# A change to a kernel

A Trainium2 kernel in raw Bass. Each change is traced through the code before it is run; then its result is given, and at the end why.

## The inputs

From the reference program:

~~~python
kernel_name = 'mk_macaron_d2_jaxref_r8_332c07'
~~~

The reference program's inputs, by name, type and shape:

~~~text
L0_attn_x: float32 [4, 1024, 128]
L0_attn_w_qkv: float32 [3072, 128]
L0_attn_w_out: float32 [128, 1024]
L0_attn_b_out: float32 [128]
L0_ffn_ln1_weight: float32 [128]
L0_ffn_ln1_bias: float32 [128]
L0_ffn_ln2_weight: float32 [128]
L0_ffn_ln2_bias: float32 [128]
L0_ffn_qkv_weight: float32 [192, 128]
L0_ffn_proj_weight: float32 [128, 128]
L0_ffn_router_weight: float32 [8, 128]
L0_ffn_moe_w1: float32 [8, 128, 256]
L0_ffn_moe_w2: float32 [8, 256, 128]
L1_attn_A: float32 [32, 32]
L1_attn_Bm: float32 [32, 128]
L1_attn_C: float32 [128, 32]
L1_attn_D: float32 [128, 128]
L1_attn_ln_w: float32 [128]
L1_attn_ln_b: float32 [128]
L1_attn_W1: float32 [512, 128]
L1_attn_b1: float32 [512]
L1_attn_W2: float32 [128, 512]
L1_attn_b2: float32 [128]
L1_ffn_w1: float32 [512, 128]
L1_ffn_b1: float32 [512]
L1_ffn_w2: float32 [128, 512]
L1_ffn_b2: float32 [128]
~~~

## The kernel

This version passes the check below. Parts that the changes do not touch are left out, as marked.

~~~python
import concourse.bass as bass
from concourse import mybir
from contextlib import ExitStack
F32 = mybir.dt.float32
F16 = mybir.dt.float16
U32 = mybir.dt.uint32
ALU = mybir.AluOpType
ACT = mybir.ActivationFunctionType
AX = mybir.AxisListType
NB, SEQ, D = 4, 1024, 128
GROUPS = SEQ // 128
EPS = 1e-5
# ... lines 13 to 21 left out
FC = 4
STATE = 32
def causal_moe_ffn(nc, S, tag, s_weights, weights_loaded, att, late_loads):
# ... lines 25 to 28 left out
    with ExitStack() as ctx:
# ... lines 30 to 50 left out
        after = sb("after", [128, NB, D])
# ... lines 52 to 73 left out
        def grp(t, g):
            return t[:, g, :, :]
# ... lines 76 to 84 left out
        sgn = att["big"][1][:, 8192:10240].bitcast(F32).rearrange("p (i c d) -> p i c d", i=2, c=FC)
        alpha = sb("alpha", [128, FC + 1])
# ... lines 87 to 94 left out
        with nc.Block() as block:
# ... lines 96 to 224 left out
            def _(pe):
# ... lines 226 to 290 left out
                def binarised():
                    pe.wait_ge(s_qkv, ONE + NB * GROUPS)
                    for i in range(2):
                        pe.wait_ge(s_bin, i + 1)
                        for c in range(FC):
# ... lines 296 to 333 left out
            def _(dve):
                def v_stats(g):
                    dve.wait_ge(S["x_loaded"][g], 16)
                    xg = grp(x, g)
# ... lines 338 to 343 left out
                def v_norm1(g, b):
                    dve.wait_ge(s_root, ONE + g + 1)
                    dve.wait_ge(s_turn1, ONE + g)
                    xg = grp(x, g)
# ... lines 348 to 446 left out
                def add_expert(g, b, e):
                    dve.wait_ge(s_down, ONE + EXPERTS * g + e + 1)
                    dve.wait_ge(s_add, ONE + EXPERTS * g + e)
                    xg = grp(x, g)
# ... lines 451 to 455 left out
                def residual(g):
                    xg = grp(x, g)
# ... lines 458 to 508 left out
                def binarise():
                    dve.wait_ge(*S["others_loaded"])
                    dve.tensor_reduce(alpha[:, 0:FC], b1, AX.X, ALU.add, apply_absolute_value=True)
                    dve.tensor_reduce(alpha[:, FC:FC + 1], b2, AX.XY, ALU.add, apply_absolute_value=True)
                    dve.drain()
                    dve.tensor_scalar(alpha[:, 0:FC], alpha[:, 0:FC], 1.0 / D, None, ALU.mult)
                    dve.tensor_scalar(alpha[:, FC:FC + 1], alpha[:, FC:FC + 1], 1.0 / (FC * 128), None, ALU.mult)
                    dve.drain()
                    dve.wait_ge(s_sign, 2)
                    for i, w in enumerate((b1, b2)):
                        for c in range(FC):
                            a = alpha[:, c:c + 1] if i == 0 else alpha[:, FC:FC + 1]
# ... lines 521 to 568 left out
def load_second_half(nc, ctx, A, S, load):
    load("bin1", [128, FC * D], A["bin1"])
    load("bin2", [128, FC * 128], A["bin2"])
# ... lines 572 to 575 left out
    load("mlp1", [128, FC * 128], A["mlp1"])
    load("mlp2", [128, FC * D], A["mlp2"])
    load("chunk_bias", [128, 2 * FC], A["chunk_bias"])
    load("rows", [128, 4, D], A["rows"].partition_broadcast(128))
def layouts_second_half(f):
    import numpy as np
    chunks_first = lambda w: w.reshape(FC, 128, -1).transpose(1, 0, 2).reshape(128, -1)
    return {
# ... lines 584 to 587 left out
        "chunk_bias": np.concatenate([f("L1_ffn_b1").reshape(FC, 128).T, f("L1_attn_b1").reshape(FC, 128).T], 1),
# ... lines 589 to 711 left out
def ffn_and_recurrence(nc, S, out, s_store, tag):
# ... lines 713 to 719 left out
    with ExitStack() as ctx:
# ... lines 721 to 732 left out
        after = sb("after", [128, NB, D])
# ... lines 734 to 752 left out
        h_pre = [sb(f"h_pre{c}", [128, 512]) for c in range(FC)]
        h_post = [sb(f"h_post{c}", [128, 512]) for c in range(FC)]
# ... lines 755 to 759 left out
        Z_AT = {1: (0,), 2: (1,), 3: (), 4: (), 5: (), 6: (2,), 7: (3, 4, 5, 6), 8: (7,)}
# ... lines 761 to 770 left out
        BIAS = {"a": 0, "r": FC, "z": 0}
# ... lines 772 to 788 left out
        def grp(g):
            return x[:, g, :, :]
        USE = {}
        EARLY = 4
        for g in range(-1, GROUPS + 1):
            e, r, a = ("e", g + 2), ("r", g - 1), ("a", g + 1)
            order = [("e", g + 1, range(EARLY if g + 1 in SOON else 0, CHUNKS))]
            if g == -1:
                order += [e + ((0, 1),), a + (range(FC),), e + ((2, 3),)]
            elif g == LATE:
                order += [(k, of, range(FC)) for k, of in (("z", 3), r, ("z", 4), ("z", 5), ("z", 6))]
            else:
                order += [r + (range(FC),), a + (range(FC),)]
                order += [("z", of, range(FC)) for of in Z_AT.get(g, ())]
                if g + 2 in SOON:
                    order += [e + (range(EARLY),)]
            for k, of, chunks in order:
                if 0 <= of < GROUPS:
                    for c in chunks:
# ... lines 808 to 830 left out
        with nc.Block() as block:
# ... lines 832 to 884 left out
            def _(pe):
# ... lines 886 to 904 left out
                def spend(ns):
                    if dense[0]:
                        return
                    spent[0] += ns
                    credit[0] += ns
                    if credit[0] >= quota[0] and scanned[0] < limit[0]:
                        step(quota[0] >= 360.0)
                        credit[0] = min(credit[0] - quota[0], quota[0])
                def hold(ns):
                    credit[0] -= ns
                def pause(n, stirred=False):
                    for _ in range(min(n, limit[0] - scanned[0])):
                        step(False)
                        if stirred:
                            stir(1, scan[1])
                limit, dense, spent = [0], [False], [0.0]
                def need(*key):
                    needed.setdefault(key, scanned[0])
                def turn_tiles(src, signal, bank, key):
                    for s in range(NB):
                        ins = nc.tensor.transpose(bank[:, s * 128:(s + 1) * 128], src[:, s, :], ident[:, :])
                        if s == NB - 1:
                            ins.then_inc(signal, 1)
                            issued[key] = scanned[0]
                        spend(150)
                def p_turn1(g):
                    pe.wait_ge(s_xn1, ONE + g + 1)
                    pe.wait_ge(s_qkv, ONE + NB * g)
                    turn_tiles(xn1, s_turn1, front, ("turn1", g))
                def p_qkv(g, s):
                    if s == 0:
                        need("turn1", g)
                        pe.wait_ge(s_ln1T, ONE + g + 1)
                    else:
                        need("qkv", g, s - 1)
                    pe.wait_ge(s_qkv, ONE + NB * g + s)
                    nc.tensor.matmul(front[:, 0:QKV], ln1T[:, s * 128:(s + 1) * 128], wqkv[:, :],
                                     start=True, stop=True).then_inc(s_q, 1)
                    issued["qkv", g, s] = scanned[0]
                    spend(680)
                def p_turn2(g, h):
                    pe.wait_ge(s_heads, ONE + g + 1)
                    pe.wait_ge(s_gshift, ONE + g)
                    if g == 0:
                        pe.wait_ge(s_qkv, ONE + 2 * NB)
                    if h >= 0:
                        pe.wait_ge(s_nT["r"], ONE + h + 1)
                    turn_tiles(pvs[:, 0:NB, :], s_turn2, turn, ("turn2", g))
                def p_proj(g):
                    need("turn2", g)
                    pe.wait_ge(s_headsT, ONE + g + 1)
                    for s in range(NB):
                        ins = nc.tensor.matmul(turn[:, s * 128:(s + 1) * 128], headsT[:, s * 128:(s + 1) * 128],
                                               wproj[:, :], start=True, stop=True)
                        if s == NB - 1:
                            ins.then_inc(s_proj, 1)
                        spend(245)
                def p_turn3(g):
                    pe.wait_ge(s_xn2, ONE + g + 1)
                    turn_tiles(xn2, s_turn3, turn, ("turn3", g))
                def p_router(g, s):
                    if s == 0:
                        need("turn3", g)
                        pe.wait_ge(s_x2T, ONE + g + 1)
                    ins = nc.tensor.matmul(turn[:, s * EXPERTS:(s + 1) * EXPERTS],
                                           x2T[g % 2][:, s * 128:(s + 1) * 128], wrouter[:, :],
                                           start=True, stop=True)
                    if s == NB - 1:
                        ins.then_inc(s_logit, 1)
                def up_product(k, g, c, weights, rhs):
                    u = USE[k, g, c]
                    if u >= 2:
                        need("h", u - 2, 0)
                        need("h", u - 2, 1)
                        pe.wait_ge(s_h, ONE + 2 * (u - 1))
                    for j in range(2):
                        half = slice(256 * j, 256 * (j + 1))
                        ins = nc.tensor.matmul(up[u % 2][:, half], weights, rhs[:, half],
                                               start=(j == 0), stop=True, skip_group_check=True)
                        if j == 1:
# ... lines 985 to 992 stand in the diff
                def e_down(g, e, routed=None):
                    u = USE["e", g, 2 * e + 1]
                    pe.wait_ge(s_add, ONE + EXPERTS * g + max(e - 1, 0))
                    if e == 1 and g >= 2:
                        pe.wait_ge(s_x["r"], ONE + g - 2)
                        pe.wait_ge(s_x["z"], ONE + z_before(g - 1))
                    for s in range(NB):
                        if s % 2 == 0:
                            need("h", u - 1, s // 2)
                            need("h", u, s // 2)
                            pe.wait_ge(s_h, ONE + 2 * u + s // 2 + 1)
                        for c in (2 * e, 2 * e + 1):
                            ins = nc.tensor.matmul(down[e % 2][:, s * 128:(s + 1) * 128],
                                                   hT[c % H_RING][:, s * 128:(s + 1) * 128],
                                                   w2[:, c * 128:(c + 1) * 128],
                                                   start=(c % 2 == 0), stop=(c % 2 == 1))
                            if s == NB - 1 and c == 2 * e + 1:
                                ins.then_inc(s_expert, 1)
                            spend(245)
                        if routed is not None:
                            p_router(routed, s)
                def p_turn(k, g):
                    pe.wait_ge(s_xn[k], ONE + g + 1)
                    turn_tiles(xn[k][g % 2], s_turn[k], turn_of(k, g), ("turn", k, g))
                def p_up(k, g, chunks=range(FC)):
                    pe.wait_ge(s_nT[k], ONE + g + 1)
                    for c in chunks:
                        up_product(k, g, c, W1[k][:, c * 128:(c + 1) * 128], nT[k][g % 2])
                def p_down(k, g, chunks):
                    for c in chunks:
                        u = USE[k, g, c]
                        if k == "r" and c == 0:
                            pe.wait_ge(s_add, ONE + EXPERTS * min(g + 3, GROUPS))
                            pe.wait_ge(s_x["z"], ONE + z_before(g + 1) - (g == GROUPS - 1))
                        if k == "z" and c == 0:
                            if odd(k, g):
                                pe.wait_ge(s_x["z"], ONE + FREE[g])
                            else:
                                pe.wait_ge(s_x["r"], ONE + r_before(g))
                        for s in range(NB):
                            if s % 2 == 0:
                                need("h", u, s // 2)
                                pe.wait_ge(s_h, ONE + 2 * u + s // 2 + 1)
                            ins = nc.tensor.matmul(misc(k, g)[:, s * 128:(s + 1) * 128],
                                                   hidden(k, g)[c][:, s * 128:(s + 1) * 128],
                                                   W2[k][:, c * 128:(c + 1) * 128], start=(c == 0 and s == 0),
                                                   stop=(c == FC - 1), skip_group_check=True)
                            if c == FC - 1 and s == NB - 1:
                                ins.then_inc(s_down[k], 1)
                            spend(245)
                def p_input(g):
                    pe.wait_ge(s_nT["p"], ONE + g + 1)
                    if g == 0:
                        pe.wait_ge(s_wide, ONE + 1)
                    nc.tensor.matmul(scan[g % 2][:, :], wideB[:, :], nT["p"][g % 2][:, :], start=True,
                                     stop=False, skip_group_check=True)
                    spend(900)
                def p_mix(g):
                    pe.wait_ge(s_tanh, ONE + 128 * (g + 1))
                    pe.wait_ge(s_gshift, ONE + min(g + 3, GROUPS))
                    for s in range(NB):
                        part = slice(128 * s, 128 * (s + 1))
                        nc.tensor.matmul(turn[:, part], state[g % 2][:, part], wideC[:, :],
                                         start=True, stop=False)
                        spend(200)
                        ins = nc.tensor.matmul(turn[:, part], nT["p"][g % 2][:, part], rnnD[:, :],
                                               start=False, stop=True)
                        if s == NB - 1:
                            ins.then_inc(s_out, 1)
                        spend(245)
                def experts(g, h):
                    back, ahead = g + 1 < GROUPS, g + 2 < GROUPS
                    dense[0] = True
                    if g not in SOON:
                        e_up(g, 0)
                    if ahead and g > 0:
                        p_turn1(g + 2)
                    if h >= 0:
                        p_mix(h)
                    if g not in SOON:
                        e_up(g, 1)
                    dense[0] = False
                    e_down(g, 0)
                    if g == 0:
                        p_turn1(g + 2)
                    for e in range(1, EXPERTS - 1):
                        e_up(g, e + 1)
                        if e <= 3 and ahead:
                            p_qkv(g + 2, e - 1)
                        if e == 5 and back:
                            p_turn3(g + 1)
                        e_down(g, e, g + 1 if e == 6 and back else None)
                        if e == 1 and h >= 0:
                            p_turn("r", h)
                        if e == 2 and back:
                            p_turn2(g + 1, h)
                        if e == 3 and ahead:
                            p_qkv(g + 2, 3)
                        if e == 3 and back:
                            p_proj(g + 1)
                    issued["exp", g + 2] = issued["gexp", g + 1] = scanned[0] - 2
                    needed["exp", g + 2] = needed["gexp", g + 1] = scanned[0]
                def second(G, h):
                    pre, post, later = G < GROUPS, h >= 0, Z_AT.get(G - 1, ())
                    if post:
                        if G + 1 < GROUPS:
                            hold(1400)
                        p_up("r", h, (0, 1))
                        hold(900)
                    if pre:
                        e_down(G, EXPERTS - 1)
                    if post:
                        p_up("r", h, (2, 3))
                        p_down("r", h, (0, 1, 2) if later else (0, 1))
                    else:
                        pause(10, G == 1)
                    if G == 0:
                        e_up(1, 0)
                        stir(10, scan[1])
                    if pre:
                        p_turn("a", G)
                    if G == 0:
                        stir(3, scan[1])
                    if post:
                        p_down("r", h, (3,) if later else (2,))
                    else:
                        pause(3, G == 1)
                    if pre:
                        p_up("a", G)
                        p_down("a", G, (0, 1))
                    else:
                        pause(10, G == 1)
                    for of in later:
                        if not pre:
                            stir(9, scan[0])
                            pe.wait_ge(s_sstats["z"], ONE + GROUPS)
                            stir(5, scan[0])
                        p_turn("z", of)
                        if not pre:
                            stir(3, scan[0])
                    if pre:
                        p_down("a", G, (2, 3))
                    else:
                        pause(3, G == 1)
                    for of in later:
# ... lines 1138 to 1146 stand in the diff
                        e_up(1, 1)
                        stir(10, scan[1])
                    if pre:
                        p_turn("p", G)
                    if G == 0:
                        stir(3, scan[1])
# ... lines 1153 to 1159 stand in the diff
                        p_input(G)
                def last_scanned(h, later):
                    dense[0] = True
                    p_turn("z", later[0])
# ... lines 1164 to 1171 stand in the diff
                    p_down("r", h, range(FC))
                    p_turn("z", later[2])
                    p_down("z", later[1], range(FC))
                    p_up("z", later[2])
                    p_turn("z", later[3])
                    p_down("z", later[2], range(FC))
                    p_up("z", later[3])
                    p_down("z", later[3], range(FC))
                def prologue():
                    p_turn2(0, -1)
                    stir(3, scan[1])
                    p_proj(0)
                    stir(10, scan[1])
                    pe.wait_ge(s_stats2, ONE + 1)
                    stir(6, scan[1])
                    p_turn3(0)
                    stir(3, scan[1])
                    for s in range(NB):
                        p_router(0, s)
                prologue()
                for g in range(-1, GROUPS + 1):
                    G, h = g + 1, g - 1
                    limit[0] = 128 * min(max(g + 1, 0), GROUPS)
                    credit[0] = 0.0
                    quota[0] = QUOTA[g]
                    if G < GROUPS:
                        experts(G, h)
                    elif h >= 0 and g != LATE:
                        p_mix(h)
                        stir(8, scan[0])
                        pe.wait_ge(s_sstats["r"], ONE + GROUPS)
                        stir(5, scan[0])
                        p_turn("r", h)
                        stir(3, scan[0])
                    if g == LATE:
                        last_scanned(h, Z_AT[LATE])
                    else:
                        second(G, h)
                    if DBG: print('BODY', g, 'spent', spent[0], 'left', limit[0] - scanned[0])
                    spent[0] = 0.0
                    pause(128)
            @block.scalar
            def _(act):
                done, limit = [0], [0]
                def tanhs(n):
                    while done[0] < n:
                        m = done[0]
                        g, t = divmod(m, 128)
                        b = g % 2
                        if t == 0 and g >= 2:
                            act.wait_ge(s_out, ONE + g - 1)
                        at = lambda tile: tile.rearrange("p (s t) -> p s t", t=128)[:, :, t]
                        act.wait_ge(s_step, ONE + m + 1)
                        nc.scalar.activation(at(state[b][0:STATE, :]), at(scan[b][0:STATE, :]),
                                             ACT.Tanh).then_inc(s_tanh, 1)
                        done[0] += 1
                def between(*key):
                    n = max(issued.get(key, 0) + 1, done[0] + 1)
                    tanhs(min(n, needed.get(key, n), limit[0]))
                    if DBG: print('ACT', key, 'issued', issued.get(key), 'needed', needed.get(key), 'slot', done[0])
                def halves(key, place):
                    for j in range(2):
                        if j == 0 or done[0] < needed.get(key, done[0]):
                            between(*key)
                        place(j, slice(256 * j, 256 * (j + 1)))
                def a_ln1T(g):
                    key = ("turn1", g)
                    between(*key)
                    act.wait_ge(s_turn1, ONE + g + 1)
                    act.wait_ge(s_q, ONE + NB * g)
                    nc.scalar.activation(ln1T[:, 0:256], front[:, 0:256], ACT.Identity, bias=lnb1[:, :],
                                         scale=lnw1[:, :])
                    between(*key)
                    nc.scalar.activation(ln1T[:, 256:512], front[:, 256:512], ACT.Identity, bias=lnb1[:, :],
                                         scale=lnw1[:, :]).then_inc(s_ln1T, 1)
                def a_qkv(g, s):
                    between("qkv", g, s)
                    if s == 0:
                        act.wait_ge(s_heads, ONE + max(g - 1, 0))
                    act.wait_ge(s_q, ONE + NB * g + s + 1)
# ... lines 1252 to 1288 left out
                def gelus(k, g):
                    for c in range(FC):
# ... lines 1291 to 1355 left out
            def _(dve):
# ... lines 1357 to 1409 left out
                def add_expert(g, e):
                    dve.wait_ge(s_expert, ONE + EXPERTS * g + e + 1)
                    dve.wait_ge(s_add, ONE + EXPERTS * g + e)
                    xg = grp(g)
# ... lines 1414 to 1418 left out
                def residual(g):
                    xg = grp(g)
                    dve.scalar_tensor_tensor(xg, after[:, :, :], 0.5, xg, ALU.mult, ALU.add)
                    dve.drain()
                def n_stats(k, g, src):
                    dve.drain()
                    for s in range(NB):
                        dve.bn_stats(sstats[k][:, s, :], src[:, s, :])
                    dve.drain()
                    for s in range(NB):
                        last = dve.bn_aggr(smv[k][:, s, :], sstats[k][:, s, :])
                    last.then_inc(s_sstats[k], 1)
                def n_norm(k, g, src):
                    dve.wait_ge(s_sroot[k], ONE + g + 1)
                    dve.wait_ge(s_turn[k], ONE + g)
                    for s in range(NB):
                        last = dve.tensor_scalar(xn[k][g % 2][:, s, :], src[:, s, :], smv[k][:, s, 0:1],
                                                 root[k][:, 1, s:s + 1], ALU.subtract, ALU.mult)
                    last.then_inc(s_xn[k], 1)
                def n_T(k, g):
                    dve.wait_ge(s_turn[k], ONE + g + 1)
                    if k in ("a", "r", "z") and g > 0:
                        dve.wait_ge(s_up, ONE + USE[k, g - 1, FC - 1] + 1)
                    if k == "r":
                        dve.tensor_scalar(nT[k][g % 2][:, :], turn_of(k, g)[:, :], S["lnw_rnn"], S["lnb_rnn"],
                                          ALU.mult, ALU.add).then_inc(s_nT[k], 1)
                    else:
                        dve.tensor_copy(nT[k][g % 2][:, :], turn_of(k, g)[:, :]).then_inc(s_nT[k], 1)
                def update_bin(k, g):
                    dve.wait_ge(s_down[k], ONE + g + 1)
                    dve.scalar_tensor_tensor(resid[:, :, :], misc(k, g)[:, :].rearrange("p (s d) -> p s d", d=D), 0.5,
                                             rows[:, 3, :].unsqueeze(1).broadcast_to([128, NB, D]), ALU.mult, ALU.add)
                    dve.drain()
                    dve.tensor_tensor(grp(g), grp(g), resid[:, :, :], ALU.add).then_inc(s_x[k], 1)
                def v_mix(g):
                    dve.wait_ge(s_out, ONE + g + 1)
                    dve.tensor_tensor(mixed[:, :, :], turn[:, :].rearrange("p (s d) -> p s d", d=D),
                                      xn["p"][g % 2][:, :, :], ALU.add)
                    n_stats("r", g, mixed)
                def v_resid(g):
                    y = xn["r"][0]
                    dve.drain()
                    dve.tensor_tensor(resid[:, :, :], y[:, :, :],
                                      rows[:, 0, :].unsqueeze(1).broadcast_to([128, NB, D]), ALU.mult)
                    dve.drain()
                    dve.tensor_tensor(resid[:, :, :], resid[:, :, :],
                                      rows[:, 1, :].unsqueeze(1).broadcast_to([128, NB, D]), ALU.add)
                    dve.drain()
                    dve.tensor_tensor(grp(g), grp(g), resid[:, :, :], ALU.add)
                    dve.drain()
                def update_mlp(g):
                    dve.wait_ge(s_down["r"], ONE + g + 1)
                    dve.tensor_tensor(grp(g), misc("r", g)[:, :].rearrange("p (s d) -> p s d", d=D), grp(g),
                                      ALU.add).then_inc(s_x["r"], 1)
                def experts(g, h):
                    back, ahead = g + 1 < GROUPS, g + 2 < GROUPS
                    for e in range(EXPERTS):
                        add_expert(g, e)
                        if e == 0 and back:
                            F.v_values(dve, g + 1)
                        if e == 0 and h >= 0:
                            n_norm("r", h, mixed)
                        if e == 1 and back:
                            F.v_heads(dve, g + 1)
                        if e == 1 and h >= 0:
                            n_T("r", h)
                        if e == 2 and h >= 0:
                            v_resid(h)
                        if e == 3 and back:
                            v_after(g + 1)
                        if e == 4 and back:
                            v_norm2(g + 1)
                        if e == 4 and ahead:
                            F.v_scores(dve, g + 2)
                            F.v_shift(dve, g + 2)
                        if e == 5 and back:
                            v_logits(g + 1)
                            residual(g + 1)
                def second(G, h):
                    pre, post, later = G < GROUPS, h >= 0, Z_AT.get(G - 1, ())
                    if pre:
                        n_stats("a", G, grp(G))
                        n_norm("a", G, grp(G))
                        n_T("a", G)
                    if later:
                        update_mlp(h)
                    for of in later:
                        n_stats("z", of, grp(of))
                    if G + 1 < GROUPS:
                        v_weights(G + 1)
                    for of in later:
                        n_norm("z", of, grp(of))
                        n_T("z", of)
                    if G + 3 < GROUPS:
                        F.v_stats(dve, G + 3)
                    if pre:
                        update_bin("a", G)
                        n_stats("p", G, grp(G))
                        n_norm("p", G, grp(G))
                        n_T("p", G)
                    if post and not later:
                        update_mlp(h)
                    if G + 3 < GROUPS:
                        F.v_norm1(dve, G + 3)
                    if G == LATE:
                        normed(Z_AT[LATE][0])
                    for of in later:
                        update_bin("z", of)
                def normed(of):
                    n_stats("z", of, grp(of))
                    n_norm("z", of, grp(of))
# ... lines 1530 to 1547 stand in the diff
                    dve.drain()
                    update_bin("z", later[3])
                for half in state:
                    last = dve.memset(half[:, :], 0.0)
                last.then_inc(s_zero, 1)
                F.v_scores(dve, 1)
                F.v_shift(dve, 1)
                v_after(0)
                F.v_stats(dve, 2)
                v_norm2(0)
                residual(0)
                v_logits(0)
                F.v_norm1(dve, 2)
                v_weights(0)
                for g in range(-1, GROUPS + 1):
                    G, h = g + 1, g - 1
                    if g == LATE:
                        last_scanned(h, Z_AT[g])
                        continue
                    if h >= 0:
                        v_mix(h)
                    if G < GROUPS:
                        experts(G, h)
                    elif h >= 0:
                        n_norm("r", h, mixed)
                        n_T("r", h)
                        v_resid(h)
                    second(G, h)
DBG = False
QUOTA = {-1: 0.0, 0: 395.0, 1: 428.0, 2: 428.0, 3: 385.0, 4: 385.0, 5: 365.0, 6: 385.0, 7: 430.0, 8: 0.0}
HEADS, HD, BLK, LEVELS = 16, 64, 16, 5
HH = HEADS // 2
FINE = SEQ // BLK
NBLK = [FINE // 2 ** (l + 1) for l in range(1, LEVELS + 1)]
BASE = [FINE + sum(NBLK[:l]) for l in range(LEVELS)]
QBLK = 96
assert BASE[-1] + NBLK[-1] == QBLK - 1
COLS = [SEQ // 2 ** l for l in range(LEVELS + 1)]
COL0 = [sum(COLS[:l]) for l in range(LEVELS + 1)]
X_UP, M_UP, A_UP, N_UP, Y_UP, DEN_UP = 16.0, 16.0, 256.0, 256.0, 64.0, 64.0
ATT_EPS = 1e-8
MASK0 = -3e38
LEAST = 1e-20
LOW = 32
def attention_layouts(f):
    import numpy as np
    w = f("L0_attn_w_qkv").reshape(3, HEADS, HD, D).transpose(0, 2, 1, 3).reshape(3, HD, HEADS * D)
    p = np.arange(128)
    head, i = p // BLK, p % BLK
    sel = np.zeros((128, 2, BLK, HEADS), np.float16)
    for half in range(2):
        sel[p, half, i, head + HH * half] = 1
    selT = sel.transpose(3, 1, 2, 0).reshape(HEADS, -1)
    own = np.zeros((128, 2, HEADS), np.float32)
    for half in range(2):
        own[p, half, head + HH * half] = 1
    return {
        "att_wq": w[0], "att_wk": w[1], "att_wv": w[2],
        "att_wo": f("L0_attn_w_out").T.reshape(HEADS, HD, D).transpose(1, 0, 2).reshape(HD, HEADS * D),
        "att_bias": f("L0_attn_b_out").reshape(1, D),
        "att_sel": sel.reshape(128, -1), "att_selT": np.concatenate([selT, np.zeros((LOW - HEADS, selT.shape[1]), np.float16), selT]),
        "att_own": own.reshape(128, -1),
        "att_mask": np.where(np.arange(BLK)[None, :] > i[:, None], MASK0, 0.0).astype(np.float32),
    }
def load_attention(nc, ctx, A, S, load):
    load("att_sel", [128, 2 * BLK * HEADS], A["att_sel"], F16)
    load("att_selT", [128, 2 * BLK * 128], A["att_selT"], F16, rows=LOW + HEADS)
    load("att_mask", [128, BLK], A["att_mask"])
    load("att_bias", [128, 1, D], A["att_bias"].partition_broadcast(128))
ATT_W = ("att_wq", "att_wk", "att_wv", "att_wo")
def attention_memory(nc, ctx, A, S, load):
    att = {n: ctx.enter_context(nc.sbuf_tensor("att_" + n, [128, HEADS * D], F16)) for n in ("Nhi", "Nlo")}
    att["Mhi"], att["Mlo"] = (S["att_M"][:, i * HEADS * D:(i + 1) * HEADS * D] for i in range(2))
    att["undo"] = ctx.enter_context(nc.sbuf_tensor("att_undo", [128, 4], F32))
    att["big"] = [S["att_big0"], ctx.enter_context(nc.sbuf_tensor("att_big1", [128, 2 * 32 * HEADS * BLK], F16))]
    att["values"] = ctx.enter_context(nc.sbuf_tensor("att_values", [128, QBLK // 2, 2, D], F16))
    for i, n in enumerate(ATT_W):
        att[n] = att["big"][0][0:HD, 4096 * i:4096 * (i + 1)].bitcast(F32)
        load(att[n], A[n])
    S_own = ctx.enter_context(nc.sbuf_tensor("att_own", [128, 2 * HEADS], F32))
# ... lines 1628 to 2308 left out
        S = {"x": sb("x_all", [128, GROUPS, NB, D])}
# ... lines 2310 to 2422 left out
~~~

## The check

Each version is built for the chip and then run in the instruction-level simulator with its race detector on. The run must end, and the outputs must be finite and agree with the reference within bounds. A version can fail by a data race, a semaphore race, a deadlock, NaN or inf, wrong values, a read of memory that it has not written, or a refusal by the build. The simulator fills memory that was never written with NaN and refuses most reads of bytes that still belong to an earlier tile.

## Change 1, to the kernel above

~~~diff
--- before.py
+++ after.py
@@ -985,8 +985,8 @@
                             ins.then_inc(s_up, 1)
                             issued["h", u, 0] = issued["h", u, 1] = scanned[0]
                         spend(470)
-                def e_up(g, e):
-                    for c in (2 * e, 2 * e + 1):
+                def e_up(g, e, chunks=(0, 1)):
+                    for c in (2 * e + i for i in chunks):
                         if c == 0:
                             pe.wait_ge(s_x2T, ONE + g + 1)
                         up_product("e", g, c, w1[:, c * 128:(c + 1) * 128], x2T[g % 2])
@@ -1138,9 +1138,11 @@
                         p_up("z", of)
                         p_down("z", of, (0, 1))
                     if post and not later:
-                        e_up(G + 1, 0)
+                        e_up(G + 1, 0, (0,))
+                        hold(900)
+                        e_up(G + 1, 0, (1,))
                         p_down("r", h, (3,))
-                        e_up(G + 1, 1)
+                        e_up(G + 1, 1, (0,))
                     if not post:
                         pause(14, G == 1)
                     if G == 0:
@@ -1153,7 +1155,7 @@
                     for of in later:
                         p_down("z", of, (2, 3))
                     if post and not later:
-                        pause(2)
+                        e_up(G + 1, 1, (1,))
                     if not post:
                         pause(3, G == 1)
                     if pre:
@@ -1164,8 +1166,9 @@
                     p_mix(h)
                     dense[0] = False
                     p_up("z", later[0])
+                    p_down("z", later[0], (0, 1))
                     p_turn("r", h)
-                    p_down("z", later[0], range(FC))
+                    p_down("z", later[0], (2, 3))
                     p_turn("z", later[1])
                     p_up("r", h)
                     p_up("z", later[1])
@@ -1530,18 +1533,20 @@
                 def last_scanned(h, later):
                     n_T("z", later[0])
                     v_mix(h)
-                    normed(later[1])
+                    n_stats("z", later[1], grp(later[1]))
                     n_norm("r", h, mixed)
+                    n_norm("z", later[1], grp(later[1]))
                     n_T("r", h)
+                    n_stats("z", later[2], grp(later[2]))
                     v_resid(h)
+                    n_T("z", later[1])
+                    n_norm("z", later[2], grp(later[2]))
                     update_bin("z", later[0])
-                    n_T("z", later[1])
-                    normed(later[2])
+                    n_T("z", later[2])
                     update_mlp(h)
                     n_stats("z", later[3], grp(later[3]))
-                    n_T("z", later[2])
+                    n_norm("z", later[3], grp(later[3]))
                     update_bin("z", later[1])
-                    n_norm("z", later[3], grp(later[3]))
                     n_T("z", later[3])
                     dve.drain()
                     update_bin("z", later[2])
~~~

### Trace

**Step 1. The diff, hunk by hunk.**
- Hunk 1: `e_up` gains `chunks=(0, 1)`; the chunk index becomes `2 * e + i`. It touches `up[u % 2]`, `w1`, `x2T[g % 2]`, `s_up`, `s_h`.
- Hunk 2: in `second`, for `post and not later`, the early expert chunks are split, with `hold(900)` after the first. The order is 0, 1, `p_down("r", h, (3,))`, 2.
- Hunk 3: chunk 3 replaces `pause(2)`, so it now follows `p_turn("p", G)`.
- Hunk 4: PE `last_scanned`: `p_down` of `later[0]` is split (0, 1) / (2, 3) around `p_turn("r", h)`.
- Hunk 5: DVE `last_scanned` reorders `n_stats`, `n_norm`, `n_T`, `update_bin` and `update_mlp`. It touches `smv`, `root`, `xn`, `nT`, `resid`, `x` and the misc and turn banks.

**Step 2. Does `e_up` still issue the same chunks in the order that `USE` numbers them?**
The default gives (2e, 2e+1), as before. The split calls give c = 0, 1, 2, 3. `if c == 0: pe.wait_ge(s_x2T, ...)` is still met in the first call. In the `USE` loop the order is r, a, z, then `e + (range(EARLY),)` with EARLY = 4.

The branch needs h >= 0 and an empty `Z_AT`, so g = 3, 4, 5 (7 is LATE, 8 has a z). G+1 is then 5, 6, 7. No r, a or z up product lies between chunk 2 and chunk 3, because `p_turn`, which stands there, does not use `up`. The numbering holds, and `pe.wait_ge(s_h, ONE + 2 * (u - 1))` still protects the bank.

**Step 3. Can chunk 3 behind `p_turn("p", G)` close a cycle?**
`p_turn("p")` waits for `s_xn["p"]`. That comes from `n_norm("p", G, ...)`, which waits for `s_sroot["p"]`. DVE before it needs `update_bin("a", G)`, hence `s_down["a"]`, and `p_down("a", G, (2, 3))` is issued earlier on PE.

Neither DVE wait names an expert chunk of G+1. A remaining link is the scalar queue: if it placed the gelu of chunk 3 ahead of work that `n_norm("p", G, ...)` still needs, PE and ACT would wait on each other. Those ACT lines are left out. Chunks 0 to 2 are still issued before the turn, so only chunk 3 is exposed. No printed line closes a cycle, and this stays a residual risk.

**Step 4. Do the scan credits break?**
`hold` only lowers `credit`. Steps not taken by `pause(2)` are taken by `spend(470)` or by the final `pause(128)`, and `limit` bounds both. ACT takes tanhs up to `min(n, needed.get(key, n), limit[0])`, so the recorded points shift with the PE trace.

**Step 5. `last_scanned` on PE, with LATE = 7, h = 6, later = 3, 4, 5, 6.**
`Z_AT[7]` is the only four-entry row. `p_down("z", 3, (0, 1))` now precedes `p_turn("r", 6)`. It needs the gelus of z3, from `p_up("z", 3)` just before, and either `s_x["z"]` at `FREE[3]` or `s_x["r"]` at `r_before(3)`; the definitions are left out. In the `USE` order z3 stands before r6, so earlier updates should suffice.

Could the split accumulation share a bank with the turn of r? The older order ran `p_turn("r")`, then the down products of z3, with no wait for `s_nT["r"]`. One shared bank would already have let a matmul race `n_T("r")`. The banks must therefore differ, and `start=(c == 0 and s == 0)` in one cannot be undone by the other's transposes.

**Step 6. DVE order by hand, against PE.**
The new order is T z3; v_mix 6; stats z4; norm r; norm z4; T r; stats z5; v_resid; T z4; norm z5; update z3; T z5; update_mlp; stats z6; norm z6; update z4; T z6.
- norm r and norm z4: both statistics are signalled before either root wait, so either root order on GpSimd works.
- T r needs `p_turn("r")`, which needs only norm r and the z3 gelus.
- T z4 needs `p_turn("z", 4)`, which follows the z3 down products.
- norm z5 waits for `s_turn["z"]` at ONE+5, which is the turn of z4. T z4 already precedes it, so `p_up("z", 4)` can run.
- T z5 needs the turn of z5, behind `p_down("r", 6)`. That asks for `s_x["z"]` at `z_before(7)`. If this counts z updates of earlier bodies (0, 1, 2), it is met. Update z3 is in any case ahead of T z5, though after norm z5.
- norm z6 waits for the turn of z5; update z4 needs `p_down("z", 4)`, which PE issues before `p_turn("z", 6)`. Both are reachable.

No cycle follows from the visible waits.

**Step 7. Single buffers.**
`smv["z"]` and `root["z"]`: stats z5 comes after norm z4, stats z6 after norm z5. GpSimd cannot rewrite `root` before the new `s_sstats` increment, so the last reader is past. `xn["z"]` for z5 was last read by the turn of z4; for z6 by the turn of z5. Both are covered by `s_turn[k], ONE + g`. `nT` is covered by the `s_up` wait in `n_T`.

**Step 8. Values and same-engine hazards.**
The Trainium skill's Vector engine page says a same-engine read after write is unsafe without separation. Stats z6 reads group 6: `v_resid(6)` ends with a drain, `update_mlp(6)` precedes, and `n_stats` opens with `dve.drain()`. Group 5 received its mlp update in body 6, where `later` is (2,).

`resid`: `v_resid` ends drained before update z3. Between update z3 and update z4 stands the drain of stats z6. Before update z5 stands the printed `dve.drain()`. These hazards are ordered.

**Step 9. Bank orders lost by the move.**
Formerly norm z5 came after update z3, so the turn of z5 also followed the read of misc z3. Now it does not; likewise the turn of z6 against the read of misc z4. Would a turn write into a bank that an update reads? The Trainium skill's PSUM page counts a TensorE write against a VectorE read of one bank and quadrant as a collision.

`turn_of` and `misc` are left out. Evidence: `p_turn("z", 3)` precedes `p_mix`, which writes `turn` with no wait on z's `n_T`, so z does not turn in `turn`. `e_down` with e == 1 waits on `s_x`, pointing to `down[1]` as one misc bank. The turn of z4 was already issued while misc z3 was awaiting its update, so those two differ. A fixed z turn bank would therefore stay clear of misc z3. `p_down("z", 4)` itself is guarded by `s_x`.

**Step 10. Weighing.**
No certain fault appears. A possible deadlock at chunk 3 (Step 3) would be met first, then a bank race in LATE (Step 9); both rest on unseen lines. The riskiest new access is the transpose of z5 before update z3 reads its bank; the earlier unguarded turn of z4 argues that the banks differ. The forecast is a pass.

Verdict before the run: it passes the check (chance of passing: 69 in 100).

### Result

The version passed the check. It also gave the right result on a Trainium2 chip.

## Why change 1 passed

A near version failed with a data race:

~~~text
RaceCondition: Single-core race (core 0)
READ(x_all) without proper synchronization with prior op WRITE(x_all) which is DVE instruction #2876, but this READ is only synchronized with DVE instructions through #2875.
Prior Instruction I-24186 : DVE TensorTensor wait:S[r_down_r]>=8 out=[dt.float32@x_all_set+3072:[[4096, 128], [1, 512]]] in=[dt.float32@r_down1_set:[[512, 128], [1, 512]], dt.float32@x_all_set+3072:[[4096, 128], [1, 512]]] op=AluOpType.add  update:S[r_x_r]++1
[cut]
~~~

From that version to this one:

~~~diff
--- before.py
+++ after.py
@@ -1544,6 +1544,6 @@
                     update_bin("z", later[0])
                     n_T("z", later[2])
+                    update_mlp(h)
                     n_stats("z", later[3], grp(later[3]))
-                    update_mlp(h)
                     n_norm("z", later[3], grp(later[3]))
                     update_bin("z", later[1])
~~~

The tightest spot is group 6 of `x_all` in the DVE's `last_scanned`. `update_mlp(h)` writes `grp(6)`, and both `n_stats("z", later[3], grp(later[3]))` and `n_norm("z", later[3], grp(later[3]))` read it. In this version `update_mlp(h)` comes first, and `n_stats` opens with `dve.drain()`, so the write is finished before either read.

Before the change, `update_bin("z", later[1])`, which has its own drain, also stood between `n_stats` and this `n_norm`. Now the norm follows directly, so the two drains inside `n_stats` and the `s_sroot` wait after its last `bn_aggr` are what separate it from the mlp write.

The near version put `update_mlp(h)` between the two. Its message names the write: a DVE TensorTensor at `x_all_set+3072`, which is 6 × 512, waiting for `r_down_r` at 8 and adding `r_down1_set`. The reader is not named; likely it is the `tensor_scalar` of `n_norm`. Its wait on `s_sroot` reaches back to the last `bn_aggr`, likely #2875, and not to #2876. Those statistics would also have preceded the mlp update.

The rule comes from the message and the Trainium skill's Vector engine page: program order on that engine does not make a read after a write safe.

The trace in hindsight. Step 8 decided it: it names `update_mlp(6)` before stats z6 and the `dve.drain()` that opens `n_stats`. It does not mention that the following norm of z6 reads the same group, which is the likely pair of the near run. Step 10 ranked other places as riskier.

Step 6 is false in saying `p_turn("r")` "needs only norm r and the z3 gelus": on the PE queue it also stands behind `p_mix` with its `s_tanh` and `s_gshift` waits, and behind the `s_x` wait at the head of `p_down("z", 3, (0, 1))`.

Step 3 (scalar order), Step 5 (`FREE`, `r_before`) and Step 9 (`turn_of`, `misc`, a fixed z turn bank) rested on left-out lines. The pass settles for the simulator that no deadlock or detected race follows; the chip run gave the right result.

To carry over. When instructions on the Vector engine are reordered, check for each in-place update that a drain or a wait covering it stands before every later read of that group, including a norm that follows its statistics directly.
